# A change to a kernel

A Trainium2 kernel in Tile for eight cores. Each change is traced through the code before it is run; then its result is given, and at the end why.

## The inputs

From the reference program:

~~~python
kernel_name = 'mk_prb_d1_jaxref_r4_e408e8'
_drawn_inputs = setup_float32
def setup_float32(seed: int=0):
    np.random.seed(seed)
    _w = jnp.asarray
    def _L0_attn_setup():
        import jax, jax.numpy as jnp
        import numpy as np
        EPS = 0.0001
        key = jax.random.key(0)
        ks = jax.random.split(key, 8)
        B, S, D, N = (4, 1024, 256, 64)
        return {'tokens': jax.random.normal(ks[0], (B, S, D), dtype=jnp.float32), 'norm_w': jnp.ones((D,), dtype=jnp.float32), 'W_in': jax.random.normal(ks[1], (N, D), dtype=jnp.float32) * (1.0 / np.sqrt(D)), 'b_in': jax.random.normal(ks[2], (N,), dtype=jnp.float32) * 0.02, 'W_out': jax.random.normal(ks[3], (D, N), dtype=jnp.float32) * (1.0 / np.sqrt(N)), 'b_out': jax.random.normal(ks[4], (D,), dtype=jnp.float32) * 0.02, 'W_skip': jax.random.normal(ks[5], (D, D), dtype=jnp.float32) * (1.0 / np.sqrt(D)), 'b_skip': jax.random.normal(ks[6], (D,), dtype=jnp.float32) * 0.02, 'log_decay': jnp.zeros((N,), dtype=jnp.float32)}
    _L0_attn_in = _L0_attn_setup()
    def _L0_ffn_setup():
        import jax, jax.numpy as jnp
        import numpy as np
        B, S, H, I, E = (2, 1024, 256, 128, 8)
        key = jax.random.key(0)
        ks = jax.random.split(key, 5)
        scale_h = 1.0 / np.sqrt(H)
        scale_i = 1.0 / np.sqrt(I)
        return {'hidden_states': jax.random.normal(ks[0], (B, S, H), dtype=jnp.float32), 'gate_w': jax.random.normal(ks[1], (E, H), dtype=jnp.float32) * scale_h, 'w_gate': jax.random.normal(ks[2], (E, I, H), dtype=jnp.float32) * scale_h, 'w_up': jax.random.normal(ks[3], (E, I, H), dtype=jnp.float32) * scale_h, 'w_down': jax.random.normal(ks[4], (E, H, I), dtype=jnp.float32) * scale_i}
    _L0_ffn_in = _L0_ffn_setup()
    _d = {'L0_attn_tokens': _L0_attn_in['tokens'], 'L0_attn_norm_w': _L0_attn_in['norm_w'], 'L0_attn_W_in': _L0_attn_in['W_in'], 'L0_attn_b_in': _L0_attn_in['b_in'], 'L0_attn_W_out': _L0_attn_in['W_out'], 'L0_attn_b_out': _L0_attn_in['b_out'], 'L0_attn_W_skip': _L0_attn_in['W_skip'], 'L0_attn_b_skip': _L0_attn_in['b_skip'], 'L0_attn_log_decay': _L0_attn_in['log_decay'], 'L0_ffn_gate_w': _L0_ffn_in['gate_w'], 'L0_ffn_w_gate': _L0_ffn_in['w_gate'], 'L0_ffn_w_up': _L0_ffn_in['w_up'], 'L0_ffn_w_down': _L0_ffn_in['w_down']}
    _x0 = _d['L0_attn_tokens']
    _d['L0_attn_tokens'] = jax.random.normal(jax.random.fold_in(jax.random.key(0), 1), (2, 2048, 256), dtype=_x0.dtype)
    del _x0
    return _d
def setup_float32(seed=0):
    import zlib
    import numpy as np
    out = dict(_drawn_inputs(seed))
    spreads = {'L0_attn_norm_w': (1.0, 0.2), 'L0_attn_log_decay': (0.0, 0.485)}
    factors = {'L0_attn_b_in': 3.839, 'L0_attn_b_out': 7.522, 'L0_attn_b_skip': 7.031}
    for name, (base, spread) in spreads.items():
        noise = np.random.default_rng([zlib.crc32(name.encode()), seed]).standard_normal(out[name].shape)
        drawn = base * np.exp(spread * noise) if base else spread * noise
        out[name] = jnp.asarray(drawn.astype(out[name].dtype))
    for name, factor in factors.items():
        out[name] = (out[name] * factor).astype(out[name].dtype)
    return out
def setup_inputs():
    return {k: jnp.asarray(v).astype(jnp.bfloat16) for k, v in setup_float32(0).items()}
~~~

## The kernel

This version passes the check below.

~~~python
from concourse import bass, mybir
from concourse.replica_groups import get_cc_xor_peer_info
ET = mybir.EngineType
AF = mybir.ActivationFunctionType
ALU = mybir.AluOpType
AX = mybir.AxisListType
BF = mybir.dt.bfloat16
F32 = mybir.dt.float32
EIGHT = ("core_a", "core_b", "hbm")
E1, E2 = 1e-5, 1e-4
def input_shard_spec():
    return {
        "L0_attn_tokens": ("core_a", ("core_b", "hbm"), None),
        "L0_ffn_w_gate": (EIGHT, None, None),
        "L0_ffn_w_up": (EIGHT, None, None),
        "L0_ffn_w_down": (EIGHT, None, None),
    }
def kernel(tc, ins, outs):
    nc = tc.nc
    with (
        tc.sbuf_pool(name="sb", bufs=1) as sb,
        tc.sbuf_pool(name="wk", bufs=4) as wk,
        tc.psum_pool(name="pa", bufs=3) as pa,
        tc.psum_pool(name="pg", bufs=5) as pg,
        tc.manual_schedule(),
    ):
        body(tc, ins, outs, sb, wk, pa, pg)
def body(tc, ins, outs, sb, wk, pa, pg):
    nc = tc.nc
    V, A, P, T = nc.vector, nc.scalar, nc.gpsimd, nc.tensor
    out = outs[0]
    x = ins["L0_attn_tokens"]
    of = out[:, :, :].rearrange("b s d -> (b s) d").rearrange("(r p i) d -> i p r d", r=8, i=4)
    def tl(shape, dt, name):
        return sb.tile(shape, dt, name=name)
    def ps(shape, dt, name):
        return pg.tile(shape, dt, name=name, tag="g")
    Wg = tl([128, 8, 256], BF, "Wg")
    Wu = tl([128, 8, 256], BF, "Wu")
    Wd = tl([128, 8, 256], BF, "Wd")
    FA = tl([128, 128], BF, "FA")
    V.memset(FA[:], 0.0)
    every = [tl([128, 8, 256], BF, "every%d" % i) for i in range(4)]
    mo = [tl([128, 256], BF, "mo%d" % i) for i in range(4)]
    with tc.collective(
        replica_groups=[list(range(8))],
        shared_outs=[Wg[:], Wu[:], Wd[:], FA[:]] + [e[:] for e in every],
        sems=11,
    ) as cc:
        xt = tl([128, 4, 256], BF, "xt")
        xr = x[:, :, :].rearrange("b (p i) d -> p (b i) d", i=4)
        wgn = tl([128, 256], BF, "wgn")
        wun = tl([128, 256], BF, "wun")
        wdn = tl([128, 2, 128], BF, "wdn")
        gwn = tl([8, 256], BF, "gwn")
        wsn = tl([128, 2, 256], BF, "wsn")
        win = tl([64, 256], BF, "win")
        wo2 = tl([128, 2, 64], BF, "wo2")
        nw = tl([128, 2], BF, "nw")
        bin_ = tl([128, 1], BF, "bin_")
        ld = tl([128, 1], BF, "ld")
        ldr = ins["L0_attn_log_decay"][:].rearrange("(p o) -> p o", o=1)
        row = lambda n: ins[n][:].rearrange("(o p) -> o p", o=1)
        bbc = tl([128, 2, 256], BF, "bbc")
        for dst, src in (
            (xt[:, 0:2], xr[:, 0:2]),
            (xt[:, 2:4], xr[:, 2:4]),
            (wgn[:], ins["L0_ffn_w_gate"][0]),
            (gwn[:], ins["L0_ffn_gate_w"][:, :]),
            (wun[:], ins["L0_ffn_w_up"][0]),
            (wdn[:], ins["L0_ffn_w_down"][0].rearrange("(p j) i -> p j i", j=2)),
            (wsn[:], ins["L0_attn_W_skip"][:, :].rearrange("(c p) d -> p c d", p=128)),
            (win[:], ins["L0_attn_W_in"][:, :]),
            (wo2[:], ins["L0_attn_W_out"][:, :].rearrange("(c p) n -> p c n", p=128)),
            (bin_[64:128, :], ins["L0_attn_b_in"][:].rearrange("(p o) -> p o", o=1)),
            (bbc[:, 0], row("L0_attn_b_out").to_broadcast([128, 256])),
            (bbc[:, 1], row("L0_attn_b_skip").to_broadcast([128, 256])),
        ):
            nc.sync.dma_start(out=dst, in_=src)
        ones = tl([128, 512], BF, "ones")
        V.memset(ones[:], 1.0)
        one1 = tl([128, 1], F32, "one1")
        V.memset(one1[:], 1.0)
        scr = tl([128, 1], F32, "scr")
        A.activation(scr[:], one1[:], AF.Sqrt)
        ini = tl([128, 1], F32, "ini")
        V.memset(ini[0:64, :], 1.0)
        V.memset(ini[64:128, :], 0.0)
        eps = tl([128, 2], F32, "eps")
        V.memset(eps[:, 0:1], E1)
        V.memset(eps[:, 1:2], E1 * E2)
        csel = tl([64, 9], F32, "csel")
        V.memset(csel[:], 0.0)
        d0 = tl([64, 2, 4], F32, "d0")
        V.memset(d0[:], 0.0)
        wiT = tl([128, 2, 128], BF, "wiT")
        V.memset(wiT[:], 0.0)
        V.memset(bin_[0:64, :], 0.0)
        pid = V.partition_id()
        iot = tl([128, 128], F32, "iot")
        P.iota(iot[:], pattern=[[1, 128]], base=0, channel_multiplier=-1, allow_small_or_imprecise_dtypes=True)
        ident = tl([128, 128], BF, "ident")
        V.tensor_scalar(ident[:], iot[:], 0.0, None, ALU.is_equal)
        for dst, src in (
            (nw[:], ins["L0_attn_norm_w"][:].rearrange("(c p) -> p c", c=2)),
            (ld[0:64, :], ldr),
            (ld[64:128, :], ldr),
        ):
            P.dma_start(out=dst, in_=src)
        desc = tl([128, 8], F32, "desc")
        P.iota(desc[:], pattern=[[-1, 8]], base=8, channel_multiplier=0, allow_small_or_imprecise_dtypes=True)
        warm = pa.tile([128, 512], F32, name="warm", tag="a")
        for _ in range(4):
            T.matmul(warm[:], ones[:, :128], ones[:], start=True, stop=True)
        xT = tl([128, 2, 512], BF, "xT")
        mg = tl([128, 256], BF, "mg")
        mu = tl([128, 256], BF, "mu")
        md = tl([128, 256], BF, "md")
        def idle(n):
            for _ in range(n):
                T.matmul(warm[:, 0:128], ones[:, :128], ones[:, :128], start=True, stop=True)
        def trans(dst, src, i):
            for c in range(2):
                T.transpose(dst[:, c], src[:, i, c * 128 : c * 128 + 128], ident[:])
        def bcast(k, dst, src, pat="R p f -> S p R f"):
            inc = cc.remote_dma_broadcast_einops(dst, src[:], remote_sem=cc.sems[k], repeat=pat)
            cc.wait_inc(cc.sems[k], inc, acquire=[dst])
        def cols(i, n=1):
            return slice(i * 128, (i + n) * 128)
        for i in range(2):
            xp = ps([128, 2, 128], BF, "xp%d" % i)
            trans(xp, xt, i)
            A.copy(xT[:, :, cols(i)], xp[:])
        wpg = ps([128, 256], BF, "wpg")
        for c in range(2):
            T.transpose(wpg[:, cols(c)], wgn[:, cols(c)], ident[:])
        A.copy(mg[:], wpg[:])
        bcast(0, Wg[:], mg)
        xp2 = ps([128, 2, 128], BF, "xp2")
        xp3 = ps([128, 2, 128], BF, "xp3")
        trans(xp2, xt, 2)
        trans(xp3, xt, 3)
        A.copy(xT[:, :, cols(2)], xp2[:])
        gps = ps([128, 2, 8], BF, "gps")
        for c in range(2):
            T.transpose(gps[:, c], gwn[:, cols(c)], ident[:8, :8])
        wpu = ps([128, 256], BF, "wpu")
        for c in range(2):
            T.transpose(wpu[:, cols(c)], wun[:, cols(c)], ident[:])
        wpd = pa.tile([128, 256], BF, name="wpd", tag="a")
        for j in range(2):
            T.transpose(wpd[:, cols(j)], wdn[:, j], ident[:])
        st = tl([128, 4, 6], F32, "st")
        mv = tl([128, 4, 2], F32, "mv")
        gwT = tl([128, 2, 8], BF, "gwT")
        for i in range(4):
            V.bn_stats(st[:, i], xt[:, i])
        for i in range(4):
            V.bn_aggr(mv[:, i], st[:, i])
        V.tensor_copy(gwT[:], gps[:])
        V.tensor_copy(xT[:, :, cols(3)], xp3[:])
        sq = tl([128, 2, 4], F32, "sq")
        rs = tl([128, 2, 4], F32, "rs")
        A.activation(sq[:, 1], mv[:, :, 1], AF.Sqrt, scale=1.0 + E2, bias=eps[:, 1:2])
        A.activation(sq[:, 0], mv[:, :, 1], AF.Sqrt, bias=eps[:, 0:1])
        A.activation(scr[:], one1[:], AF.Silu)
        V.tensor_copy(mu[:], wpu[:])
        bcast(1, Wu[:], mu)
        G1 = ps([128, 8], F32, "G1")
        L = ps([128, 4, 8], F32, "L")
        for c in range(2):
            T.matmul(G1[:], ones[:, :128], gwT[:, c], start=(c == 0), stop=(c == 1))
        for i in range(4):
            for c in range(2):
                T.matmul(L[:, i], xT[:, c, cols(i)], gwT[:, c], start=(c == 0), stop=(c == 1))
        swp = pa.tile([128, 3, 256], BF, name="swp", tag="a")
        for c in range(2):
            for k in range(2):
                T.transpose(swp[:, c, cols(k)], wsn[:, k, cols(c)], ident[:])
        ips = ps([128, 2, 64], BF, "ips")
        for c in range(2):
            T.transpose(ips[:, c], win[:, cols(c)], ident[:64, :64])
        V.reciprocal(rs[:, 1], sq[:, 1])
        lt = tl([128, 4, 8], F32, "lt")
        V.tensor_tensor(
            lt[:],
            mv[:, :, 0].unsqueeze(2).to_broadcast([128, 4, 8]),
            G1[:].unsqueeze(1).to_broadcast([128, 4, 8]),
            ALU.mult,
        )
        x2 = tl([128, 4, 256], BF, "x2")
        x2T = tl([128, 2, 512], BF, "x2T")
        def mkx2(i):
            V.tensor_scalar(x2[:, i], xt[:, i], mv[:, i, 0:1], rs[:, 1, i : i + 1], ALU.subtract, ALU.mult)
        nms = tl([128, 4], F32, "nms")
        V.scalar_tensor_tensor(nms[:], mv[:, :, 0], -1.0, rs[:, 1], ALU.mult, ALU.mult)
        for i in (3, 2):
            P.tensor_scalar(x2[:, i], xt[:, i], rs[:, 1, i : i + 1], nms[:, i : i + 1], ALU.mult, ALU.add)
        x2p = [ps([128, 2, 128], BF, "x2p%d" % i) for i in range(2)]
        rp0 = ps([128, 128], F32, "rp0")
        x2p += [None, None]
        x2p[3] = ps([128, 2, 128], BF, "x2p3")
        x2p[2] = ps([128, 2, 128], BF, "x2p2")
        ups = ps([128, 512], F32, "ups")
        cps = ps([128, 512], F32, "cps")
        mkx2(0)
        trans(x2p[0], x2, 0)
        V.tensor_tensor(lt[:], L[:], lt[:], ALU.subtract)
        V.reciprocal(rs[:, 0], sq[:, 0])
        mx = tl([128, 4], F32, "mx")
        V.tensor_reduce(mx[:], lt[:], AX.X, ALU.max)
        rq = tl([128, 4], F32, "rq")
        nmr = tl([128, 4], F32, "nmr")
        V.scalar_tensor_tensor(rq[:], rs[:, 0], 0.5, sq[:, 1], ALU.mult, ALU.mult)
        V.tensor_tensor(wiT[:, :, 64:128], ips[:], nw[:].unsqueeze(2).to_broadcast([128, 2, 64]), ALU.mult)
        tv = tl([128, 4], F32, "tv")
        V.tensor_tensor(tv[:], mx[:], rs[:, 0], ALU.mult)
        th = tl([128, 4], F32, "th")
        A.activation(th[:], tv[:], AF.Tanh, scale=0.5)
        trans(x2p[3], x2, 3)
        eq = tl([128, 4, 8], F32, "eq")
        V.tensor_tensor(eq[:], lt[:], mx[:].unsqueeze(2).to_broadcast([128, 4, 8]), ALU.is_equal)
        P.tensor_tensor(eq[:], eq[:], desc[:].unsqueeze(1).to_broadcast([128, 4, 8]), ALU.mult)
        V.tensor_copy(x2T[:, :, cols(0)], x2p[0][:])
        for h in range(2):
            for c in range(2):
                T.transpose(swp[64 * h : 64 * h + 64, 2, cols(c)], wo2[:, c], ident[:])
        A.copy(x2T[:, :, cols(3)], x2p[3][:])
        G = tl([128, 2, 4], BF, "G")
        V.scalar_tensor_tensor(G[:, 0], th[:], 1.0, rq[:], ALU.add, ALU.mult)
        mkx2(1)
        V.tensor_reduce(G[:, 1], eq[:], AX.X, ALU.max)
        trans(x2p[2], x2, 2)
        A.copy(x2T[:, :, cols(2)], x2p[2][:])
        A.copy(md[:].rearrange("p (h j) -> p j h", j=2), wpd[:].rearrange("p (j h) -> p j h", j=2))
        bcast(2, Wd[:], md)
        nwf = tl([128, 2], F32, "nwf")
        P.tensor_copy(nwf[:], nw[:])
        def upt(i):
            for c in range(2):
                T.matmul(ups[:, cols(i)], wiT[:, c], x2T[:, c, cols(i)], start=(c == 0), stop=(c == 1))
        upt(0)
        rps = pa.tile([128, 512], F32, name="rps", tag="a")
        T.matmul(rp0[:], G[:, 0, 0:1].to_broadcast([128, 128]), ident[:], start=True, stop=True)
        for i in range(1, 4):
            T.matmul(rps[:, cols(i)], G[:, 0, i : i + 1].to_broadcast([128, 128]), ident[:], start=True, stop=True)
        upt(3)
        trans(x2p[1], x2, 1)
        for i in range(4):
            T.matmul(cps[:, cols(i)], G[:, 1, i : i + 1].to_broadcast([128, 128]), ident[:], start=True, stop=True)
        upt(2)
        cb = tl([128, 512], BF, "cb")
        dec = tl([128, 1], F32, "dec")
        A.activation(dec[:], ld[:], AF.Tanh, scale=0.5)
        A.copy(cb[:], cps[:])
        xsT = tl([128, 2, 512], BF, "xsT")
        mask = tl([128, 8, 512], BF, "mask")
        def mkxs(i):
            s = cols(i)
            V.tensor_tensor(xsT[:, :, s], x2T[:, :, s], (rps[:, s] if i else rp0[:]).unsqueeze(1).to_broadcast([128, 2, 128]), ALU.mult)
        def mkmask(e, eng=V):
            eng.tensor_scalar(mask[:, e], cb[:], float(8 - e), None, ALU.is_equal)
        mkxs(0)
        V.tensor_copy(x2T[:, :, cols(1)], x2p[1][:])
        V.scalar_tensor_tensor(nmr[:], mv[:, :, 0], -1.0, rs[:, 0], ALU.mult, ALU.mult)
        V.tensor_scalar(dec[:], dec[:], 0.5, 0.5, ALU.mult, ALU.add)
        mkxs(1)
        for e in range(4):
            mkmask(e)
        rb = tl([128, 256], BF, "rb")
        uT = tl([128, 512], BF, "uT")
        S = tl([128, 512], BF, "S")
        Sr = S[:].rearrange("n (p i) -> n i p", i=4)
        xres = tl([128, 4, 256], F32, "xres")
        bsum = tl([128, 256], F32, "bsum")
        r1 = tl([128, 4], F32, "r1")
        def mkres(i):
            if i < 2:
                P.tensor_scalar(xres[:, i], xt[:, i], r1[:, i : i + 1], nmr[:, i : i + 1], ALU.mult, ALU.add)
            else:
                A.activation(xres[:, i], xt[:, i], AF.Identity, scale=r1[:, i : i + 1], bias=nmr[:, i : i + 1])
            P.tensor_tensor(xres[:, i], xres[:, i], bsum[:], ALU.add)
        accs = {}
        wsT = tl([128, 2, 256], BF, "wsT")
        def acc(t):
            return accs[t][:]
        def skip(t):
            for c in range(2):
                T.matmul(acc(t), x2T[:, c, cols(t)], wsT[:, c], start=False, stop=False)
        steps = [(0, 0, 4), (1, 0, 4), (0, 4, 4), (1, 4, 4), (2, 0, 4), (2, 4, 4), (3, 0, 4), (3, 4, 2), (3, 6, 2)]
        hs, sgs, us, sms = {}, {}, {}, {}
        def up(k, part):
            t, q, n = steps[k]
            ts = slice(t * 128, t * 128 + 128)
            p_ = ps([128, n, 128], F32, part)
            W = Wg if part == "g" else Wu
            for j in range(n):
                for c in range(2):
                    T.matmul(p_[:, j], W[:, q + j, c * 128 : c * 128 + 128], xsT[:, c, ts], start=(c == 0), stop=(c == 1))
            if part == "u" and k in (0, 8):
                us[k] = p_
                return
            r_ = wk.tile([128, n, 128], BF, name="s" + part)
            if part == "g":
                A.activation(r_[:], p_[:], AF.Silu)
                sgs[k] = r_
            else:
                A.copy(r_[:], p_[:])
                us[k] = r_
        def hmul(k, part=None):
            t, q, n = steps[k]
            if part != 1:
                sms[k] = wk.tile([128, n, 128], BF, name="sm")
                V.tensor_tensor(sms[k][:], sgs[k][:], mask[:, q : q + n, cols(t)], ALU.mult)
            if part != 0:
                hs[k] = wk.tile([128, n, 128], BF, name="h")
                V.tensor_tensor(hs[k][:], us[k][:], sms[k][:], ALU.mult)
        def down(k, stop=False, part=slice(0, 4)):
            t, q, n = steps[k]
            if q == 0 and part.start == 0:
                accs[t] = pa.tile([128, 256], F32, name="acc%d" % t, tag="a")
            for j in range(n)[part]:
                T.matmul(acc(t), hs[k][:, j], Wd[:, q + j], start=(q == 0 and j == 0), stop=(stop and j == n - 1))
        woS = tl([128, 256], BF, "woS")
        def states(t, stop):
            T.matmul(acc(t), Sr[:, t], woS[:], start=False, stop=stop)
        def res(t):
            V.tensor_tensor(mo[t][:], accs[t][:], xres[:, t], ALU.add)
        up(0, "g")
        A.copy(rb[:], rps[:, 256:512])
        def mkxsp(i):
            P.tensor_tensor(
                xsT[:, :, cols(i)], x2T[:, :, cols(i)],
                rb[:, cols(i - 2)].unsqueeze(1).to_broadcast([128, 2, 128]), ALU.mult,
            )
        mkmask(7, P)
        mkxsp(2)
        mkxsp(3)
        P.tensor_scalar(r1[:], rs[:, 0], 1.0, None, ALU.add)
        P.tensor_tensor(bsum[:], bbc[:, 0], bbc[:, 1], ALU.add)
        mkres(0)
        upt(1)
        A.activation(
            uT[:].rearrange("n (p i) -> n i p", i=4), ups[:].rearrange("n (i p) -> n i p", i=4), AF.Identity, bias=bin_[:]
        )
        up(0, "u")
        mkmask(4)
        hmul(0, 0)
        mkmask(5)
        hmul(0, 1)
        for k in (1, 2):
            up(k, "g")
            up(k, "u")
        fps = ps([128, 128], F32, "fps")
        for c in range(2):
            A.activation(wsT[:, c], swp[:, c], AF.Copy, scale=nwf[:, c : c + 1])
        frow = tl([1, 64], BF, "frow")
        hmul(1, 0)
        mkmask(6)
        hmul(1, 1)
        V.tensor_tensor_scan(S[:], dec[:].to_broadcast([128, 512]), uT[:], ini[:], ALU.mult, ALU.add)
        down(0)
        up(3, "g")
        up(3, "u")
        down(1, part=slice(0, 3))
        T.matmul(fps[:], S[:, 511:512].to_broadcast([128, 128]), ident[:], start=True, stop=True)
        hmul(2, 0)
        V.tensor_copy(frow[:], fps[0:1, 64:128])
        bcast(3, FA[0:8, 0:64], frow, "R p f -> S (R p) f")
        mkres(1)
        down(1, part=slice(3, 4))
        A.copy(woS[64:128, :], swp[64:128, 2])
        woT = tl([64, 256], BF, "woT")
        A.copy(woT[:], swp[0:64, 2])
        V.tensor_copy(d0[:, :, 1:4], S[0:64, 511:512].unsqueeze(2).to_broadcast([64, 2, 3]))
        hmul(2, 1)
        up(4, "g")
        up(4, "u")
        mkres(2)
        mkres(3)
        down(2, part=slice(0, 2))
        ftp = ps([128, 8], F32, "ftp")
        T.matmul(ftp[:], FA[:], ident[:, :8], start=True, stop=True)
        fT = tl([64, 8], F32, "fT")
        V.tensor_copy(fT[:], ftp[0:64, :])
        hmul(3, 0)
        down(2, part=slice(2, 4))
        V.tensor_tensor_scan(csel[:, 1:9], d0[:].rearrange("p a b -> p (a b)"), fT[:], 0.0, ALU.mult, ALU.add)
        V.memset(csel[:, 4:5], 0.0)
        car = tl([64, 1], F32, "car")
        V.tensor_copy(car[:], csel[:, bass.ds(pid, 1)])
        V.tensor_scalar(woS[0:64, :], woT[:], car[:], None, ALU.mult)
        hmul(3, 1)
        skip(0)
        skip(1)
        up(5, "g")
        up(5, "u")
        states(0, True)
        hmul(4, 0)
        res(0)
        hmul(4, 1)
        down(3)
        states(1, True)
        up(6, "g")
        up(6, "u")
        res(1)
        hmul(5)
        down(4)
        skip(2)
        down(5)
        states(2, True)
        hmul(6)
        res(2)
        for part in "gu":
            for k in (7, 8):
                up(k, part)
        ah = [pa.tile([128, 128], F32, name="ah%d" % h, tag="a") for h in range(2)]
        def down3(k, h):
            t, q, n = steps[k]
            for j in range(n):
                T.matmul(ah[h][:], hs[k][:, j], Wd[:, q + j, cols(h)], start=(q + j == 0), stop=(q + j == 7))
        def res3(h):
            V.tensor_tensor(mo[3][:, cols(h)], ah[h][:], xres[:, 3, cols(h)], ALU.add)
        down3(6, 0)
        down3(6, 1)
        hmul(7, 0)
        hmul(8, 0)
        hmul(7, 1)
        hmul(8, 1)
        def skip3(h):
            for c in range(2):
                T.matmul(ah[h][:], x2T[:, c, cols(3)], wsT[:, c, cols(h)], start=False, stop=False)
            T.matmul(ah[h][:], Sr[:, 3], woS[:, cols(h)], start=False, stop=False)
        skip3(0)
        down3(7, 0)
        skip3(1)
        down3(8, 0)
        down3(7, 1)
        down3(8, 1)
        res3(0)
        res3(1)
        groups = [
            [(4, slice(1, 8))],
            [(5, slice(1, 8))],
            [(6, slice(1, 7)), (7, slice(7, 8))],
            [(8, slice(1, 3)), (9, slice(3, 6)), (10, slice(6, 8))],
        ]
        slot = [{q: k for k, g in gs for q in range(8)[g]} for gs in groups]
        for arm in tc.SwitchCoreId([ET.Pool, ET.SP], n=128):
            r = arm.logical % 8
            if r:
                pi = get_cc_xor_peer_info(arm.logical, r)
                def send(dst, src, k):
                    cc.remote_dma(
                        dst, src, remote_sem=cc.sems[k],
                        pid=pi.peer_pid, routing_id=pi.peer_routing_id, dma_engine_mask=pi.peer_dma_mask,
                    )
                for i in range(4):
                    send(every[i][:, r], mo[i][:], slot[i][r])
            else:
                w = [bin(get_cc_xor_peer_info(arm.logical + q, q).peer_dma_mask).count("1") for q in range(1, 8)]
                cc.wait_entry_barrier(synchronizes=[e[:] for e in every])
                for i in range(4):
                    for k, g in groups[i]:
                        cc.wait_inc(cc.sems[k], sum(([0] + w)[g]), acquire=[every[i][:, g]])
                for i in range(4):
                    nc.sync.dma_start(out=of[i][:, 0], in_=mo[i][:])
                    for k, g in groups[i]:
                        for h in (slice(1, 5), slice(5, 8)) if i == 0 else (g,):
                            nc.sync.dma_start(out=of[i][:, h], in_=every[i][:, h])
~~~

## The check

Each version is built for the chip and then run in the instruction-level simulator with its race detector on. The run must end, and the outputs must be finite and agree with the reference within bounds. A version can fail by a data race, a semaphore race, a deadlock, NaN or inf, wrong values, a read of memory that it has not written, or a refusal by the build. The simulator fills memory that was never written with NaN and refuses most reads of bytes that still belong to an earlier tile. Tile gives a tile its slot at its first write; tiles of one tag take their slots in the order in which the code first writes them, while other ready work may be reordered; a deadlock over slots is found when the kernel is built.

## Change 1, to the kernel above

~~~diff
--- before.py
+++ after.py
@@ -86,9 +86,10 @@
         ini = tl([128, 1], F32, "ini")
         V.memset(ini[0:64, :], 1.0)
         V.memset(ini[64:128, :], 0.0)
-        eps = tl([128, 2], F32, "eps")
-        V.memset(eps[:, 0:1], E1)
-        V.memset(eps[:, 1:2], E1 * E2)
+        eps = tl([128, 1], F32, "eps")
+        V.memset(eps[:], E1 * E2)
+        expo = tl([128, 4], F32, "expo")
+        V.memset(expo[:], -0.5)
         csel = tl([64, 9], F32, "csel")
         V.memset(csel[:], 0.0)
         d0 = tl([64, 2, 4], F32, "d0")
@@ -157,12 +158,14 @@
             V.bn_stats(st[:, i], xt[:, i])
         for i in range(4):
             V.bn_aggr(mv[:, i], st[:, i])
+        va = tl([128, 4], F32, "va")
+        V.tensor_scalar(va[:], mv[:, :, 1], E1, None, ALU.add)
         V.tensor_copy(gwT[:], gps[:])
         V.tensor_copy(xT[:, :, cols(3)], xp3[:])
-        sq = tl([128, 2, 4], F32, "sq")
+        sq = tl([128, 4], F32, "sq")
         rs = tl([128, 2, 4], F32, "rs")
-        A.activation(sq[:, 1], mv[:, :, 1], AF.Sqrt, scale=1.0 + E2, bias=eps[:, 1:2])
-        A.activation(sq[:, 0], mv[:, :, 1], AF.Sqrt, bias=eps[:, 0:1])
+        P.tensor_tensor(rs[:, 0], va[:], expo[:], ALU.pow)
+        A.activation(sq[:], mv[:, :, 1], AF.Sqrt, scale=1.0 + E2, bias=eps[:])
         A.activation(scr[:], one1[:], AF.Silu)
         V.tensor_copy(mu[:], wpu[:])
         bcast(1, Wu[:], mu)
@@ -180,7 +183,7 @@
         ips = ps([128, 2, 64], BF, "ips")
         for c in range(2):
             T.transpose(ips[:, c], win[:, cols(c)], ident[:64, :64])
-        V.reciprocal(rs[:, 1], sq[:, 1])
+        V.reciprocal(rs[:, 1], sq[:])
         lt = tl([128, 4, 8], F32, "lt")
         V.tensor_tensor(
             lt[:],
@@ -206,13 +209,11 @@
         mkx2(0)
         trans(x2p[0], x2, 0)
         V.tensor_tensor(lt[:], L[:], lt[:], ALU.subtract)
-        V.reciprocal(rs[:, 0], sq[:, 0])
         mx = tl([128, 4], F32, "mx")
         V.tensor_reduce(mx[:], lt[:], AX.X, ALU.max)
         rq = tl([128, 4], F32, "rq")
         nmr = tl([128, 4], F32, "nmr")
-        V.scalar_tensor_tensor(rq[:], rs[:, 0], 0.5, sq[:, 1], ALU.mult, ALU.mult)
-        V.tensor_tensor(wiT[:, :, 64:128], ips[:], nw[:].unsqueeze(2).to_broadcast([128, 2, 64]), ALU.mult)
+        V.scalar_tensor_tensor(rq[:], rs[:, 0], 0.5, sq[:], ALU.mult, ALU.mult)
         tv = tl([128, 4], F32, "tv")
         V.tensor_tensor(tv[:], mx[:], rs[:, 0], ALU.mult)
         th = tl([128, 4], F32, "th")
@@ -220,18 +221,17 @@
         trans(x2p[3], x2, 3)
         eq = tl([128, 4, 8], F32, "eq")
         V.tensor_tensor(eq[:], lt[:], mx[:].unsqueeze(2).to_broadcast([128, 4, 8]), ALU.is_equal)
-        P.tensor_tensor(eq[:], eq[:], desc[:].unsqueeze(1).to_broadcast([128, 4, 8]), ALU.mult)
         V.tensor_copy(x2T[:, :, cols(0)], x2p[0][:])
+        V.tensor_tensor(eq[:], eq[:], desc[:].unsqueeze(1).to_broadcast([128, 4, 8]), ALU.mult)
         for h in range(2):
             for c in range(2):
                 T.transpose(swp[64 * h : 64 * h + 64, 2, cols(c)], wo2[:, c], ident[:])
         A.copy(x2T[:, :, cols(3)], x2p[3][:])
         G = tl([128, 2, 4], BF, "G")
         V.scalar_tensor_tensor(G[:, 0], th[:], 1.0, rq[:], ALU.add, ALU.mult)
+        V.tensor_tensor(wiT[:, :, 64:128], ips[:], nw[:].unsqueeze(2).to_broadcast([128, 2, 64]), ALU.mult)
+        V.tensor_reduce(G[:, 1], eq[:], AX.X, ALU.max)
         mkx2(1)
-        V.tensor_reduce(G[:, 1], eq[:], AX.X, ALU.max)
-        trans(x2p[2], x2, 2)
-        A.copy(x2T[:, :, cols(2)], x2p[2][:])
         A.copy(md[:].rearrange("p (h j) -> p j h", j=2), wpd[:].rearrange("p (j h) -> p j h", j=2))
         bcast(2, Wd[:], md)
         nwf = tl([128, 2], F32, "nwf")
@@ -239,15 +239,17 @@
         def upt(i):
             for c in range(2):
                 T.matmul(ups[:, cols(i)], wiT[:, c], x2T[:, c, cols(i)], start=(c == 0), stop=(c == 1))
-        upt(0)
         rps = pa.tile([128, 512], F32, name="rps", tag="a")
         T.matmul(rp0[:], G[:, 0, 0:1].to_broadcast([128, 128]), ident[:], start=True, stop=True)
         for i in range(1, 4):
             T.matmul(rps[:, cols(i)], G[:, 0, i : i + 1].to_broadcast([128, 128]), ident[:], start=True, stop=True)
+        upt(0)
         upt(3)
-        trans(x2p[1], x2, 1)
+        trans(x2p[2], x2, 2)
+        A.copy(x2T[:, :, cols(2)], x2p[2][:])
         for i in range(4):
             T.matmul(cps[:, cols(i)], G[:, 1, i : i + 1].to_broadcast([128, 128]), ident[:], start=True, stop=True)
+        trans(x2p[1], x2, 1)
         upt(2)
         cb = tl([128, 512], BF, "cb")
         dec = tl([128, 1], F32, "dec")
~~~

### Trace

1. The hunks in order.
- Hunk 1: `eps` shrinks to [128,1] holding `E1 * E2`. New `expo` [128,4] F32 is filled with -0.5.
- Hunk 2: new `va` = variance + E1 on Vector. `sq` shrinks to [128,4]. `rs[:, 0]` now comes from a `pow` on gpsimd. One Sqrt activation goes.
- Hunk 3: the reciprocal for `rs[:, 1]` reads `sq[:]`.
- Hunk 4: the reciprocal for `rs[:, 0]` goes, `rq` reads `sq[:]`, and the `wiT` multiply leaves this place.
- Hunk 5: the `eq` by `desc` multiply moves from gpsimd to Vector, after the `x2T` tile 0 copy. The `wiT` multiply and the `G[:, 1]` reduce come before `mkx2(1)`. The `x2p[2]` transpose and copy leave.
- Hunk 6: `upt(0)` moves after the `rp0`/`rps` matmuls. `trans(x2p[2])` and its copy come after `upt(3)`. `trans(x2p[1])` comes after the `cps` matmuls. Tag "g" (5 slots) is touched.

2. Does any reader still use the dropped columns? `eps` was read only by the two Sqrt activations; the survivor reads `bias=eps[:]`, a [128,1] operand holding 1e-9, the old column 1. `sq` is read by `V.reciprocal(rs[:, 1], sq[:])` and by `rq`. No `sq[:, 0]` or `sq[:, 1]` remains in the printed code. Closed.

3. Is the new `rs[:, 0]` the same number? Before: 1/sqrt(var + 1e-5). Now `va` = var + 1e-5 and `expo` = -0.5, so `pow` gives (var + 1e-5)^-0.5, the same quantity in F32. The variance of 256 samples is near 1 and never negative, so the base is positive and no NaN arises. `rq` = `rs[:, 0]` * 0.5 * `sq`, with `sq` = sqrt(var*(1+E2) + E1*E2), matches the old `sq[:, 1]`. The expert choice is not touched: `lt` and `mx` do not read `rs[:, 0]`; only `tv`, `rq`, `nmr` and `r1` do.

4. Who writes each operand of the pow? `va` is written whole by `V.tensor_scalar(va[:], mv[:, :, 1], E1, None, ALU.add)`, after the four `bn_aggr` calls fill `mv`. `expo` is written whole by its memset. The output `rs[:, 0]` is [128,4], like both inputs. All three lie in SBUF, so the rule that GpSimd cannot touch PSUM is kept. All are F32, so no low-precision output is made. Whether this engine's two-tensor form takes `pow` is not stated by the Trainium skill. The operand arrangement is consistent (full tensor exponent, equal shapes), and nothing printed refuses it. This is a residual risk, not a finding.

5. Are the readers of `rs[:, 0]` after the pow? `rq`, `tv` and `nmr` on Vector and `r1` on gpsimd all follow it in the code. The Vector readers are cross-engine, and Tile records that dependency. For `r1`, the Trainium skill's GPSIMD page warns that consecutive Pool instructions do not synchronise the cores. Here `r1` reads what the pow wrote, and Tile records that dependency too. Closed.

6. Can the pow on the gpsimd queue close a cycle? It waits for `va`, which needs only `xt` and Vector work. The earlier gpsimd items include iotas, loads and the `bcast(0)` send, which needs `mg` from `wpg`, from the loads. None needs `rs[:, 0]`. The x2 writes for tiles 3 and 2 follow and need `rs[:, 1]` and `nms`, which come from `sq` on Scalar. No loop.

7. The moved `eq` multiply. `desc` is written by the gpsimd iota long before. `eq` is written by `is_equal`, multiplied in place on Vector, then read by `V.tensor_reduce(G[:, 1], eq[:], AX.X, ALU.max)`. The order `is_equal`, copy, multiply, `G[:, 0]`, `wiT`, reduce keeps write before read. Both inputs start at partition 0, so the Vector page's different-quadrant hang condition does not arise. Values stay 8-e, exact in bf16.

8. Slots of tag "g". First-write order is now xp0, xp1, wpg, xp2, xp3, gps, wpu, G1, L, ips, x2p0, x2p3, rp0, ups, x2p2, cps, x2p1, then the `up` tiles. With five slots, each tile needs the one five before it freed in the worst case:
- x2p0 needs gps: freed by the `gwT` copy.
- x2p3 needs wpu: freed by the `mu` copy.
- rp0 needs G1: freed by the first `lt` multiply.
- ups needs L: freed by the `lt` subtract.
- x2p2 needs ips: freed by the `wiT` multiply, now after `G[:, 0]`.
- cps needs x2p0: freed by the `x2T` tile 0 copy.
- x2p1 needs x2p3: freed by the Scalar copy of tile 3.

Every release stands earlier in the code than the write that needs it.

9. Does holding ips longer make a cycle? The `wiT` multiply waits on Vector behind `G[:, 0]`, which waits on `th` and `rq`. `th` needs `tv`, which needs `mx` and the pow. The TensorE work ahead (x2p0, x2p3, the `swp` third part) needs none of `wiT`. The first TensorE user is `upt(0)`, now behind the `rp0` and `rps` matmuls, which need only `G[:, 0]` and `ident`. The chain runs one way.

10. The slots afterwards. Live are rp0, ups, x2p2, cps, x2p1. `up(0, "g")` needs rp0 freed by `mkxs(0)`, and it reads that step's `xsT` output anyway. `up(0, "u")` has a free slot at the latest once ups is freed by the `uT` activation, which is written before it, after `upt(1)`. For `up(1, "g")`, `up(1, "u")` and `up(2, "g")` three more slots come free: x2p2 after its Scalar copy, cps after `cb`, and x2p1 after Vector's copy. Then `up(2, "u")` needs up0g, freed by its Silu, and `fps` needs up0u, freed by `hmul(0, 1)`, earlier in the code. No deadlock.

11. Tag "a" has three slots: warm, wpd, swp, then rps. rps needs warm, whose only accesses are the four early matmuls. acc0 needs wpd, freed by the `md` copy; acc1 needs rps, freed by `mkxs(1)` and `rb`. `md` on Scalar now comes before the tile 2 copy, which only hastens this.

12. Scalar against TensorE. The Scalar order is th, the x2T tile 3 copy, md, the x2T tile 2 copy, dec, cb. The tile 2 copy waits for `trans(x2p[2])`, which is behind `upt(0)` and `upt(3)`; those need `wiT` and `x2T` tiles 0 and 3, all available earlier. `cb` waits for cps, whose `G[:, 1]` no longer stands behind `mkx2(1)`. `upt(2)` follows the tile 2 copy in the code.

13. Vector against TensorE. `mkxs(0)` needs rp0 and `x2T` tile 0. The tile 1 copy needs `trans(x2p[1])`, whose x2 tile 1 is written by `mkx2(1)` before it. TensorE reaches that transpose after cps, which waits on `G[:, 1]` and a slot already freed. No Vector instruction ahead of it waits for later TensorE work.

14. Accumulation in ups and the other banks. Each `upt(i)` starts and stops before the next column group begins, in the order 0, 3, 2, 1. The PSUM page says `first_mm` clears bits and not data, so finished columns stay. rp0, ups, x2p2, cps and x2p1 are separate tiles in separate banks, so interleaved transposes disturb nothing.

15. Semaphores: `bcast(2, Wd[:], md)` still follows the `md` copy with index 2 and the same increment. No wait or index changed. SBUF growth is a few dozen bytes per partition at most.

16. Weighing: no fault was found. The riskiest new access is the gpsimd `pow` on `va` and `expo`; its inputs are closed by `V.memset(expo[:], -0.5)` and the `va` add, and only its legality stays unstated. The slot reorder closes through the `wiT` multiply freeing ips before `trans(x2p[2], x2, 2)`. The forecast is that the version passes, with a build refusal as the main alternative.

Verdict before the run: it passes the check (chance of passing: 88 in 100).

### Result

The version passed the check.

## Why change 1 passed

A near version failed with a data race:

~~~text
concourse.bass_interp.WorkerRaceCondition: Worker process crashed during simulation: 1 (exit code 1), 2 (exit code 1), 3 (exit code 1), 4 (exit code 1), 5 (exit code 1), 6 (exit code 1), 7 (exit code 1)
[cut]
~~~

From that version to this one:

~~~diff
--- before.py
+++ after.py
@@ -233,5 +233,4 @@
         V.tensor_reduce(G[:, 1], eq[:], AX.X, ALU.max)
         mkx2(1)
-        A.copy(x2T[:, :, cols(2)], x2p[2][:])
         A.copy(md[:].rearrange("p (h j) -> p j h", j=2), wpd[:].rearrange("p (j h) -> p j h", j=2))
         bcast(2, Wd[:], md)
@@ -248,4 +247,5 @@
         upt(3)
         trans(x2p[2], x2, 2)
+        A.copy(x2T[:, :, cols(2)], x2p[2][:])
         for i in range(4):
             T.matmul(cps[:, cols(i)], G[:, 1, i : i + 1].to_broadcast([128, 128]), ident[:], start=True, stop=True)
~~~

The place most easily broken is the moved evacuation of `x2p[2]`. In this version `trans(x2p[2], x2, 2)` stands after `upt(3)`, and `A.copy(x2T[:, :, cols(2)], x2p[2][:])` follows it directly, so the copy is traced as a reader of what the transposes write and waits for them. `upt(2)` then reads `x2T` columns of tile 2 after that copy.

In the near version the copy stands before `A.copy(md[:]...`, ahead of the transposes in the code. Dependencies are tracked from accesses in traced order, so that copy had no earlier write of `x2p[2]` to wait for. It would be the first access of a PSUM tile that nothing had written, and the later transposes would not order it after themselves. The printed message gives only `WorkerRaceCondition` for workers 1 to 7 and names no pair, so which access the Scalar read of `x2p[2]` races with is not shown. The two versions differ only in the place of this copy, so the differing line is tied to the message even though the pair is not.

The rule, that a read must be traced after the write that it consumes, comes from Tile's dependency tracking in traced order. The other moves keep write before read: `wiT` before `upt(0)`, `eq` before its reduce.

The trace in hindsight. The forecast was right. Steps 8 and 12 carry it: step 8 places x2p2's slot after the `wiT` multiply, and step 12 has the tile 2 copy wait for `trans(x2p[2])`, though neither singles out the copy's place after the transpose as the main risk.

Step 6 is loose but not wrong: `bcast(0)` and the gpsimd items need no `rs[:, 0]`. Step 8's list of freed slots recounts correctly with five slots, as does step 11's with three.

The pass settles the doubt left open in step 4, whether the build and simulator take `ALU.pow` in a gpsimd `tensor_tensor`; on a chip this is not run.

One statement of step 10 is false: `fps` is first written by its matmul after `up(3, "g")` and `up(3, "u")`, not where `ps` is called. By first-write order `up(3, "g")` has a free slot at the latest once up0u is freed, `up(3, "u")` once up1g is too, and `fps` once up1u is, which the Scalar copy in `up(1, "u")` frees. These releases also stand earlier in the code, so the conclusion of no deadlock holds.

To carry over. When a transpose into PSUM is moved later in a Tile kernel, check that its evacuating copy moves with it and still stands after it in the code, because a copy written before its producer gets no dependency on it.
